# A change to a kernel

A Trainium2 kernel in raw Bass. Each change is traced through the code before it is run; then its result is given, and at the end why.

## The inputs

The reference program's inputs, by name, type and shape:

~~~text
L0_attn_x: float32 [4, 1024, 128]
L0_attn_Wq: float32 [128, 128]
L0_attn_bq: float32 [128]
L0_attn_Wk: float32 [128, 128]
L0_attn_bk: float32 [128]
L0_attn_Wv: float32 [128, 128]
L0_attn_bv: float32 [128]
L0_attn_Wo: float32 [128, 128]
L0_attn_bo: float32 [128]
L0_attn_rel_emb: float32 [32, 16]
L0_ffn_q_node_w: float32 [15, 128]
L0_ffn_q_node_b: float32 [15]
L0_ffn_q_w1: float32 [16, 128, 64]
L0_ffn_q_b1: float32 [16, 64]
L0_ffn_q_w2: float32 [16, 64, 128]
L0_ffn_q_b2: float32 [16, 128]
L0_ffn_k_node_w: float32 [15, 128]
L0_ffn_k_node_b: float32 [15]
L0_ffn_k_w1: float32 [16, 128, 64]
L0_ffn_k_b1: float32 [16, 64]
L0_ffn_k_w2: float32 [16, 64, 128]
L0_ffn_k_b2: float32 [16, 128]
L0_ffn_v_node_w: float32 [15, 128]
L0_ffn_v_node_b: float32 [15]
L0_ffn_v_w1: float32 [16, 128, 64]
L0_ffn_v_b1: float32 [16, 64]
L0_ffn_v_w2: float32 [16, 64, 128]
L0_ffn_v_b2: float32 [16, 128]
L1_attn_Wq: float32 [128, 128]
L1_attn_Wk: float32 [128, 128]
L1_attn_Wv: float32 [128, 128]
L1_ffn_W_r: float32 [128, 128]
L1_ffn_W_k: float32 [128, 128]
L1_ffn_W_v: float32 [128, 128]
L1_ffn_mu_r: float32 [128]
L1_ffn_mu_k: float32 [128]
~~~

## The kernel

This version passes the check below. Parts that the changes do not touch are left out, as marked.

~~~python
from contextlib import ExitStack
import concourse.bass as bass
from concourse import mybir
ALU = mybir.AluOpType
ACT = mybir.ActivationFunctionType
AXX = mybir.AxisListType.X
F32, F32R = mybir.dt.float32, mybir.dt.float32r
BF16 = mybir.dt.bfloat16
P = 128
B = 4
T = 1024
D = 128
HEADS = 16
HD = D // HEADS
NT = B * T // P
TPB = T // P
CH = 512
TPC = CH // P
CPB = T // CH
# ... lines 20 to 27 left out
NEAR = 2 * P
# ... lines 29 to 40 left out
PAIRS = 6
HALF = 64
PROWS = PAIRS * HD
SHIFTS = 2
# ... lines 45 to 50 left out
class Mem:
# ... lines 52 to 55 left out
    def ps(self, name, shape, dt=F32):
# ... lines 57 to 59 left out
class Norm:
# ... lines 61 to 65 left out
        self.inv, self.half = m.sb("inv", [P, 2, cols]), m.sb("half", [P, 2, cols])
# ... lines 67 to 71 left out
    def statistics(self, dve, c):
        j, at = c // self.group, c % self.group * TPC
# ... lines 74 to 76 left out
        for t in range(TPC):
            dve.bn_aggr(self.mv[:, j % 2, at + t, :], self.stats[:, c % 2, t, :]).then_inc(self.means_done, 1)
# ... lines 79 to 84 left out
    def refine(self, dve, j):
# ... lines 86 to 90 left out
        dve.reciprocal(r, self.root[:, u, :]).then_inc(self.inverted, 1)
        dve.wait_ge(self.inverted, j + 1)
        dve.scalar_tensor_tensor(t, r, -0.5, r, ALU.mult, ALU.mult).then_inc(self.halved, 1)
        dve.wait_ge(self.halved, j + 1)
        dve.tensor_tensor(t, t, self.var[:, u, :], ALU.mult).then_inc(self.scaled, 1)
        dve.wait_ge(self.scaled, j + 1)
        dve.scalar_tensor_tensor(r, t, 1.5, r, ALU.add, ALU.mult).then_inc(self.inv_ready, 1)
        dve.wait_ge(self.inv_ready, j + 1)
        dve.scalar_tensor_tensor(self.shift[:, u, :], self.mv[:, u, :, 0], -1.0, r, ALU.mult, ALU.mult).then_inc(self.shift_ready, 1)
    def apply(self, act, c):
        u, j, at = c % 2, c // self.group, c % self.group * TPC
# ... lines 102 to 113 left out
def project_heads(nc, m, g, w, hand, ins=None):
    first = ins is not None
# ... lines 116 to 120 left out
    psT = [m.ps(f"psT{u}", [P, CH]) for u in range(2)]
    psQK = [m.ps(f"psQK{u}", [P, 2, CH]) for u in range(2)]
    psV = [m.ps(f"psV{u}", [P, CH]) for u in range(2)]
    xnT_ready, qk_done, v_done, v_taken = m.sem("xnT_ready"), m.sem("qk_done"), m.sem("v_done"), m.sem("v_taken")
    hi_ready, rest_ready, mid_ready, lo_ready = m.sem("hi_ready"), m.sem("rest_ready"), m.sem("mid_ready"), m.sem("lo_ready")
    if first:
# ... lines 127 to 129 left out
        rel, onehot, erow = m.sb("rel", [BUCKETS, HEADS]), m.sb("onehot", [BUCKETS, ERW]), m.sb("erow", [HEADS, ERW])
# ... lines 131 to 139 left out
    def everyone(name):
# ... lines 141 to 144 left out
        return bass.AP(a.tensor, 0, [[0, P], [1, n]])
    def column(name):
        return ins[name].rearrange("(d o) -> d o", o=1)
    with nc.Block() as block:
        @block.sync
        def _(sp):
            def load_x(c):
                src = bass.AP(ins["L0_attn_x"].tensor, c * CH * D, [[D, P], [P * D, TPC], [1, D]])
                sp.dma_start(g["x"][:, c * TPC:(c + 1) * TPC, :], src).then_inc(x_loaded[c], 16)
            def opening():
# ... lines 155 to 170 left out
                sp.dma_start(g["masks"][HALF:P, :, :], g["masks"][0:HALF, :, :]).then_inc(masks_copied, 16)
                sp.wait_ge(erow_stored, 16)
                sp.dma_start(g["ebias"][:, :, :], bass.AP(g["erow_dram"].tensor, 1, [[1, P], [ERW, HEADS], [1, NEAR]])).then_inc(eb_loaded, 16)
                for f, nm in enumerate("qkv"):
                    sp.dma_start(g["node_b"][:, f * NODES:(f + 1) * NODES], everyone(f"L0_ffn_{nm}_node_b")).then_inc(later_loaded, 16)
                for i, name in enumerate(["L1_attn_Wq", "L1_attn_Wk", "L1_attn_Wv"]):
                    sp.dma_start(g["w_c"][:, i, :], ins[name]).then_inc(later_loaded, 16)
            def store(c, part, ready):
                sp.wait_ge(ready, 2 * c + 2)
                u = c % BUFS
                at = c // CPB * (PAIRS * P * T) + c % CPB * CH
                for i, (dst, (start, step, count)) in enumerate(((g["q_dram"], Q_PAIRS[part]), (g["k_dram"], K_PAIRS[part]))):
                    src = parts[u][:, i, part, :]
                    sp.dma_start(bass.AP(dst.tensor, at + start * P * T, [[T, P], [step * P * T, count], [1, CH]]),
                                 bass.AP(src.tensor, src.offset, [list(src.ap[0]), [0, count], [1, CH]])).then_inc(stored[u], 16)
# ... lines 186 to 204 left out
        def _(dve):
# ... lines 206 to 209 left out
            def rests(c):
                for i in range(2):
# ... lines 212 to 214 left out
                    if first:
                        ins_ = dve.scalar_tensor_tensor(rest[:, c % 2, i, :], psQK[c % 2][:, i, :], g["bias_qk"][:, i:i + 1],
                                                        parts[c % BUFS][:, i, 0, :], ALU.add, ALU.subtract)
                    else:
                        ins_ = dve.scalar_tensor_tensor(rest[:, c % 2, i, :], psQK[c % 2][:, i, :], HEAD_SCALE if i == 0 else 1.0,
                                                        parts[c % BUFS][:, i, 0, :], ALU.mult, ALU.subtract)
                    ins_.then_inc(rest_ready, 1)
            def values(c):
                dve.wait_ge(v_done, c + 1)
                v_all = g["v_all"][:, :, :, :].rearrange("p h (c t) e -> p c t h e", t=TPC)[:, c]
                vin = psV[c % 2][:, :].rearrange("p (t h e) -> p t h e", t=TPC, h=HEADS)
                if first:
                    bv = g["bv"][:, :]
                    bv = bass.AP(bv.tensor, bv.offset, [list(bv.ap[0]), [0, TPC], [HD, HEADS], [1, HD]])
# ... lines 229 to 235 left out
            if first:
                dve.wait_ge(erow_ready, 1)
                dve.memset(erow[:, NEAR + 1:ERW], 0.0).then_inc(erow_ready, 1)
# ... lines 239 to 250 left out
        def _(pool):
            if first:
# ... lines 253 to 255 left out
                pool.memset(g["masks"][:, :, :], 0.0).then_inc(made, 1)
# ... lines 257 to 260 left out
                pool.affine_select(out=g["tri"][:, :], in_=g["tri"][:, :], compare_op=ALU.is_ge, fill=0.0, base=0,
                                   pattern=[[1, NEAR]], channel_multiplier=-1).then_inc(made, 1)
                def choose(table, at, width, op, fill, base, step, down):
                    t = g["masks"][0:HALF, table, at:at + width]
                    pool.affine_select(out=t, in_=t, compare_op=op, fill=fill, base=base, pattern=[[step, width]],
# ... lines 266 to 269 left out
                for table, last in ((0, HALF - 1), (1, 0)):
                    choose(table, 0, P, ALU.not_equal, 1.0, 0, -1, 1)
                    choose(table, P, P, ALU.not_equal, 1.0, HALF, -1, 1)
# ... lines 273 to 275 left out
                    if table == 0:
                        choose(0, P, P, ALU.is_ge, 1.0, P * last - HALF, 1, -P)
                        choose(0, 2 * P, HALF, ALU.is_ge, NEG, 0, -1, 1)
                    else:
                        choose(1, 0, P, ALU.is_ge, 1.0, HALF - 1, -1, P)
                        choose(1, 2 * P, HALF, ALU.is_ge, NEG, 0, 1, -1)
                    choose(table, 2 * P, HALF, ALU.is_ge, NEG, alone[0], 0, alone[1])
            for t in hand.kS:
# ... lines 284 to 290 left out
            for c in range(NCH):
                if first:
                    bias(c)
                for i in range(2):
                    pool.wait_ge(mid_ready, 2 * c + i + 1)
                    p = parts[c % BUFS]
                    pool.tensor_tensor(p[:, i, 2, :], rest[:, c % 2, i, :], p[:, i, 1, :], ALU.subtract).then_inc(lo_ready, 1)
        @block.scalar
        def _(act):
# ... lines 300 to 316 left out
            if first:
                with nc.allow_non_contiguous_dma(reason="columns of biases, once"):
# ... lines 319 to 322 left out
                act.activation(erow[:, :], psV[1][0:HEADS, 0:ERW], ACT.Exp, scale=HEAD_SCALE).then_inc(erow_ready, 1)
# ... lines 324 to 345 left out
        def _(pe):
# ... lines 347 to 366 left out
            if first:
                pe.wait_ge(rel_loaded, 32)
                pe.matmul(psV[1][0:HEADS, 0:ERW], rel[:, :], onehot[:, :], start=True, stop=True).then_inc(bias_ready, 1)
# ... lines 370 to 384 left out
class Ring:
# ... lines 386 to 391 left out
    def rows(self, n):
        return 0 if n == 0 else self.index(n - 1, ROWS)
    def bank(self, i):
        return self.banks[i % len(self.banks)]
    def row(self, i):
        return HALF * (i % 2)
class Handed:
    SLOTS, STORES = 6, 2 * PARTS
    def __init__(self, m, g, buffers):
        self.g = g
        self.qS = [m.sb(f"qS{u}", [P, T], BF16) for u in range(self.SLOTS)]
        self.kS = [m.sb(f"kS{u}", [P, T], BF16) for u in range(self.SLOTS)]
        self.parts = [g["wide_raw"][:, u, :].rearrange("p (i r c) -> p i r c", i=2, r=PARTS) for u in range(buffers)]
        self.stored = [m.sem(f"stored{u}") for u in range(buffers)]
        self.cleared = m.sem("cleared")
        self.loaded = [m.sem(f"s_loaded{u}") for u in range(self.SLOTS)]
        self.o_stored = [m.sem(f"o_stored{p}") for p in range(2)]
    def wait_stored(self, sp, b):
        for c in range(b * CPB, (b + 1) * CPB):
            n = len(self.stored)
            sp.wait_ge(self.stored[c % n], 16 * self.STORES * (c // n + 1))
    def load(self, sp, n):
        u = n % self.SLOTS
        at = (n // HEADS) * PAIRS * P * T + (n % HEADS) * HD * T
        for tile, src in ((self.qS[u], self.g["q_dram"]), (self.kS[u], self.g["k_dram"])):
            for r in (0, HALF):
                sp.dma_start(tile[r:r + PROWS, :], bass.AP(src.tensor, at, [[P * T, PAIRS], [T, HD], [1, T]])).then_inc(self.loaded[u], 16)
    def store_heads(self, sp, n):
        p = n % 2
        sp.dma_start(bass.AP(self.g["o_dram"].tensor, n * (VW * T), [[2 * P, 4], [T, VW], [1, 2 * P]]), self.g["oT"][:, p, :]).then_inc(self.o_stored[p], 16)
    def wait_heads(self, sp, b):
        for p in range(2):
            sp.wait_ge(self.o_stored[p], 16 * (b + 1) * HEADS // 2)
def load_shifts(sp, tile, mrow, done):
    for r in (PROWS, HALF + PROWS):
        sp.dma_start(tile[r:r + SHIFTS, :].rearrange("s (q w) -> s q w", w=P), mrow[:, :]).then_inc(done, 16)
def attend_causal(nc, m, g, hand, gather):
    NG = HEADS * B
    BUFS = hand.SLOTS
    qS, kS, s_loaded, o_stored, oT = hand.qS, hand.kS, hand.loaded, hand.o_stored, g["oT"]
    PIECES = [[(0, 0, 512)], [(0, 512, 512)], [(1, 128, 512)], [(1, 640, 384), (7, 896, 128)], [(2, 256, 512)],
              [(2, 768, 256), (6, 768, 256)], [(3, 384, 512)], [(3, 896, 128), (5, 640, 384)], [(4, 512, 512)]]
    UNITS = len(PIECES)
# ... lines 435 to 446 stand in the diff
            for of, first, count in pieces:
                if of == kb and first <= qb * P < first + count:
                    return at + qb * P - first
                at += count
        raise AssertionError((kb, qb))
    def near_width(kb):
        return min(NEAR, T - kb * P)
    probs = [m.sb(f"probs{p}", [P, UNITS * CH]) for p in range(2)]
    v_ones = [m.sb(f"v_ones{v}", [P, TPB, VW]) for v in range(3)]
    mx = m.sb("mx", [P, 2, TPB])
    nm = m.sb("nm", [P, 2, SHIFTS, TPB], BF16)
    mrow = [m.sb(f"mrow{p}", [SHIFTS * TPB, P], BF16) for p in range(2)]
    psM = [m.ps(f"psM{i}", [P, T]) for i in range(2)]
    psS = [m.ps(f"psS{i}", [P, CH]) for i in range(3)]
    psO = m.ps("psO", [P, CH])
    ring = Ring(ORDER, NG, psS)
    pool_ready = m.sem("pool_ready")
    r_loaded = [m.sem(f"r_loaded{u}") for u in range(BUFS)]
    maxima_done, max_taken, block_taken = m.sem("maxima_done"), m.sem("max_taken"), m.sem("block_taken")
    nm_hi, nm_ready = m.sem("nm_hi"), m.sem("nm_ready")
    slot_done, slot_taken = m.sem("slot_done"), m.sem("slot_taken")
    near_done, v_staged = m.sem("near_done"), m.sem("v_staged")
    pv_done, o_taken = m.sem("pv_done"), m.sem("o_taken")
    with nc.Block() as block:
        @block.sync
        def _(sp):
            def load_s(n):
                u = n % BUFS
                if n >= BUFS:
                    sp.wait_ge(slot_done, ring.index(n - BUFS, UNITS - 1) + 1)
                if n % HEADS == 0:
                    hand.wait_stored(sp, n // HEADS)
                hand.load(sp, n)
            def load_r(n):
                sp.wait_ge(slot_taken, ring.rows(n) + 1)
                load_shifts(sp, qS[n % BUFS], mrow[n % 2], r_loaded[n % BUFS])
            def store_o(n):
                sp.wait_ge(o_taken, n + 1)
                hand.store_heads(sp, n)
            for n in range(EARLY, 4):
                load_s(n)
            sp.wait_ge(hand.cleared, BUFS)
            load_r(0)
            for n in range(NG):
                if n + 4 < NG:
                    load_s(n + 4)
                if n >= 2:
                    store_o(n - 2)
                if n + 1 < NG:
                    load_r(n + 1)
                if n > HEADS and n % HEADS == 4:
                    hand.wait_heads(sp, n // HEADS - 1)
                    gather.load_den(sp, n // HEADS - 1)
                if n > HEADS and n % HEADS == 6:
                    gather.load_num(sp, n // HEADS - 1)
            for b in range(B - 1):
                gather.store_inverse(sp, b)
            for b in range(B - 1):
                gather.load_inverse(sp, b)
            store_o(NG - 2)
            store_o(NG - 1)
        @block.vector
        def _(dve):
            for n in range(NG):
                p = n % 2
                for i, blocks in enumerate(MAXIMA):
                    dve.wait_ge(maxima_done, n * NM + i + 1)
                    at = 0
                    for qb in blocks:
# ... lines 516 to 535 stand in the diff
                pool.memset(v[:, :, :], 0.0).then_inc(pool_ready, 1)
            pool.wait_ge(pool_ready, len(v_ones))
            for v in v_ones:
                pool.memset(v[:, :, HD:2 * HD], 1.0).then_inc(pool_ready, 1)
            pool.wait_ge(pool_ready, 2 * len(v_ones))
            def stage_v(n):
                if n >= 3:
# ... lines 543 to 557 stand in the diff
        def _(act):
            def take_rows(n):
                act.wait_ge(slot_done, ring.rows(n) + 1)
                if n >= 2:
                    act.wait_ge(r_loaded[(n - 2) % BUFS], ((n - 2) // BUFS + 1) * 32)
                act.activation(mrow[n % 2][:, :], ring.bank(ring.rows(n))[0:SHIFTS * TPB, 0:P], ACT.Copy).then_inc(slot_taken, 1)
            def take_o(n):
                act.wait_ge(pv_done, n + 1)
                if n >= 2:
                    act.wait_ge(o_stored[n % 2], (n // 2) * 16)
                act.activation(oT[:, n % 2, :], psO[:, 0:2 * P], ACT.Copy).then_inc(o_taken, 1)
            take_rows(0)
            for n in range(NG):
                for slot in ORDER:
                    if slot == ROWS:
                        if n + 1 < NG:
                            take_rows(n + 1)
                        continue
                    i = ring.index(n, slot)
                    act.wait_ge(slot_done, i + 1)
                    if slot == 0 and n >= 2:
                        act.wait_ge(pv_done, n - 1)
                    act.activation(probs[n % 2][:, slot * CH:(slot + 1) * CH], ring.bank(i)[:, :], ACT.Exp).then_inc(slot_taken, 1)
                    if slot == 0 and n >= 2:
                        take_o(n - 2)
            take_o(NG - 2)
            take_o(NG - 1)
        @block.tensor
        def _(pe):
            def mask(out, r, table, stop=True):
                m2 = g["masks"][r:r + HALF, table, :]
                for half in range(2):
                    done = pe.matmul(out[:, half * HALF:(half + 1) * HALF], m2[:, half * P:(half + 1) * P], m2[:, 2 * P:2 * P + HALF],
                                     start=False, stop=stop and half == 1)
                return done
            def maxima(n, i):
                if n >= NG:
                    return
                u, k = n % BUFS, n * NM + i
                if k >= 2:
                    pe.wait_ge(max_taken, k - 1)
# ... lines 599 to 616 stand in the diff
                    return
                i = ring.rows(n)
                pe.wait_ge(nm_ready, n + 1)
                if i >= 3:
                    pe.wait_ge(slot_taken, i - 2)
                pe.matmul(ring.bank(i)[0:SHIFTS * TPB, 0:P], nm[:, n % 2, :, :].rearrange("p s q -> p (s q)"), g["identb"][:, :],
                          start=True, stop=True).then_inc(slot_done, 1)
            def scores(n, unit):
                i, u = ring.index(n, unit), n % BUFS
                if unit == 0:
                    pe.wait_ge(r_loaded[u], (n // BUFS + 1) * 32)
                if i >= 3:
                    pe.wait_ge(slot_taken, i - 2)
                ps, r = ring.bank(i), ring.row(i)
                at = 0
                for kb, first, count in PIECES[unit]:
                    diagonal = first == kb * P
                    last = pe.matmul(ps[:, at:at + count], kS[u][r:r + RROWS, kb * P:(kb + 1) * P], qS[u][r:r + RROWS, first:first + count],
                                     start=True, stop=not diagonal)
                    if diagonal:
                        last = mask(ps[:, at:at + P], r, 1)
                    at += count
                last.then_inc(slot_done, 1)
            def values(n, part):
                if n < 0:
# ... lines 642 to 650 stand in the diff
                    far = place(kb, TPB - 1 - c)
                    if kb <= c:
                        a = place(kb, c)
                        last = pe.matmul(out.rearrange("p (q w) -> p q w", w=P), v[:, kb, :],
                                         bass.AP(pr.tensor, a, [list(pr.ap[0]), [far - a, 2], [1, P]]),
                                         start=kb == 0, stop=(c, kb) in ENDS, tile_position=(0, c * VW))
                    else:
                        last = pe.matmul(out[:, P:2 * P], v[:, kb, :], pr[:, far:far + P],
                                         start=False, stop=(c, kb) in ENDS, tile_position=(0, c * VW))
                if part == 2:
                    last.then_inc(pv_done, 1)
            for i in range(NM):
                maxima(0, i)
# ... lines 664 to 687 stand in the diff
            values(NG - 1, 2)
def attend_full(nc, m, g, hand, gather):
    NG = HEADS * B
    BUFS = hand.SLOTS
    qS, kS, s_loaded, o_stored, oT = hand.qS, hand.kS, hand.loaded, hand.o_stored, g["oT"]
    ORDER = [(0, 0), (0, 1), (1, 0), (1, 1), (2, 0), (2, 1), (3, 0), (3, 1), ROWS, (4, 0), (4, 1), (5, 0), (5, 1), (6, 0), (6, 1), (7, 0), (7, 1)]
    probs = [m.sb(f"probs{p}", [P, TPB, T]) for p in range(2)]
    masked = [m.sb(f"masked{p}", [P, TPB, P]) for p in range(2)]
    v_ones = [m.sb(f"v_ones{v}", [P, TPB, VW]) for v in range(3)]
    spare = g["wide_raw"][:, 3, :].bitcast(F32)
    v_only = [spare[:, v * TPB * VW:(v + 1) * TPB * VW].rearrange("p (t w) -> p t w", w=VW) for v in range(3)]
    ones_only = m.sb("ones_only", [P, VW])
    mx = m.sb("mx", [P, 2, TPB])
    nm = m.sb("nm", [P, 2, SHIFTS, TPB], BF16)
    mrow = [m.sb(f"mrow{p}", [SHIFTS * TPB, P], BF16) for p in range(2)]
    psM = [m.ps(f"psM{i}", [P, T]) for i in range(2)]
    psS = [m.ps(f"psS{i}", [P, CH]) for i in range(3)]
    psO = m.ps("psO", [P, CH])
    ring = Ring(ORDER, NG, psS)
    pool_ready = m.sem("pool_ready")
    r_loaded = [m.sem(f"r_loaded{u}") for u in range(BUFS)]
    maxima_done, max_taken = m.sem("maxima_done"), m.sem("max_taken")
    nm_hi, nm_ready = m.sem("nm_hi"), m.sem("nm_ready")
    slot_done, slot_taken = m.sem("slot_done"), m.sem("slot_taken")
    near_done, v_staged = m.sem("near_done"), m.sem("v_staged")
    pv_done, o_taken = m.sem("pv_done"), m.sem("o_taken")
    with nc.Block() as block:
        @block.sync
        def _(sp):
            def load_s(n):
                u = n % BUFS
                if n >= BUFS:
                    sp.wait_ge(slot_done, ring.index(n - BUFS, (7, 1)) + 1)
                if n % HEADS == 0:
                    hand.wait_stored(sp, n // HEADS)
                hand.load(sp, n)
            def load_r(n):
                sp.wait_ge(slot_taken, ring.rows(n) + 1)
                load_shifts(sp, qS[n % BUFS], mrow[n % 2], r_loaded[n % BUFS])
# ... lines 727 to 733 left out
            for n in range(NG):
                if n + 4 < NG:
# ... lines 736 to 738 left out
                if n + 1 < NG:
                    load_r(n + 1)
                if n > HEADS and n % HEADS == 4:
                    hand.wait_heads(sp, n // HEADS - 1)
                    gather.load_den(sp, n // HEADS - 1)
                if n > HEADS and n % HEADS == 6:
                    gather.load_num(sp, n // HEADS - 1)
            for b in range(B - 1):
                gather.store_inverse(sp, b)
            for b in range(B - 1):
                gather.load_inverse(sp, b)
            store_o(NG - 2)
            store_o(NG - 1)
        @block.vector
        def _(dve):
            for n in range(NG):
                for k in range(TPB):
                    dve.wait_ge(maxima_done, n * TPB + k + 1)
                    if k == 0 and n >= 2:
                        dve.wait_ge(nm_ready, n - 1)
                    dve.tensor_reduce(mx[:, n % 2, k:k + 1], psM[k % 2][:, :], AXX, ALU.max, negate=True).then_inc(max_taken, 1)
            for b in range(B - 1):
                gather.reciprocal(dve, b)
        @block.gpsimd
        def _(pool):
# ... lines 764 to 771 left out
            def minus_maxima(n):
                p = n % 2
                pool.wait_ge(max_taken, (n + 1) * TPB)
                if n >= 2:
                    pool.wait_ge(slot_done, ring.rows(n - 2) + 1)
                pool.tensor_copy(nm[:, p, 0, :], mx[:, p, :]).then_inc(nm_hi, 1)
                pool.wait_ge(nm_hi, n + 1)
                pool.tensor_tensor(nm[:, p, 1, :], mx[:, p, :], nm[:, p, 0, :], ALU.subtract).then_inc(nm_ready, 1)
            def stage_v(n):
                if n >= 3:
                    pool.wait_ge(pv_done, n - 2)
                src = g["v_all"][:, n % HEADS, n // HEADS * TPB:(n // HEADS + 1) * TPB, :]
                pool.tensor_copy(v_ones[n % 3][:, :, 0:HD], src)
                pool.tensor_copy(v_only[n % 3][:, :, 0:HD], src).then_inc(v_staged, 1)
            minus_maxima(0)
            for n in range(NG):
                if n + 1 < NG:
                    minus_maxima(n + 1)
                stage_v(n)
                for kb in range(TPB):
                    pool.wait_ge(slot_taken, ring.index(n, (kb, kb * P // CH)) + 1)
                    pool.tensor_tensor(masked[n % 2][:, kb, :], probs[n % 2][:, kb, kb * P:(kb + 1) * P], g["tri"][:, 0:P],
                                       ALU.mult).then_inc(near_done, 1)
        @block.scalar
        def _(act):
            def take_rows(n):
                act.wait_ge(slot_done, ring.rows(n) + 1)
                if n >= 2:
                    act.wait_ge(r_loaded[(n - 2) % BUFS], ((n - 2) // BUFS + 1) * 32)
                act.activation(mrow[n % 2][:, :], ring.bank(ring.rows(n))[0:SHIFTS * TPB, 0:P], ACT.Copy).then_inc(slot_taken, 1)
# ... lines 802 to 807 left out
            for n in range(NG):
                for slot in ORDER:
                    if slot == ROWS:
                        if n + 1 < NG:
                            take_rows(n + 1)
                        continue
                    kb, h = slot
                    i = ring.index(n, slot)
                    act.wait_ge(slot_done, i + 1)
                    if slot == (0, 0) and n >= 2:
                        act.wait_ge(pv_done, n - 1)
                    act.activation(probs[n % 2][:, kb, h * CH:(h + 1) * CH], ring.bank(i)[:, :], ACT.Exp).then_inc(slot_taken, 1)
                    if slot == (0, 0) and n >= 2:
                        take_o(n - 2)
            take_o(NG - 2)
            take_o(NG - 1)
        @block.tensor
        def _(pe):
            def maxima(n, k):
                if n >= NG:
                    return
                u, i = n % BUFS, n * TPB + k
                if i >= 2:
                    pe.wait_ge(max_taken, i - 1)
                if k == 0:
                    pe.wait_ge(s_loaded[u], (n // BUFS + 1) * 64)
                for h in range(2):
                    r = HALF * h
                    last = pe.matmul(psM[k % 2][:, h * CH:(h + 1) * CH], qS[u][r:r + PROWS, k * P:(k + 1) * P], kS[u][r:r + PROWS, h * CH:(h + 1) * CH],
                                     start=True, stop=True)
                last.then_inc(maxima_done, 1)
            def rows(n):
                if n >= NG:
                    return
                i = ring.rows(n)
                pe.wait_ge(nm_ready, n + 1)
                if i >= 3:
                    pe.wait_ge(slot_taken, i - 2)
                pe.matmul(ring.bank(i)[0:SHIFTS * TPB, 0:P], nm[:, n % 2, :, :].rearrange("p s q -> p (s q)"), g["identb"][:, :],
                          start=True, stop=True).then_inc(slot_done, 1)
            def scores(n, kb, h):
                i, u = ring.index(n, (kb, h)), n % BUFS
                r = ring.row(i)
# ... lines 851 to 854 left out
                pe.matmul(ring.bank(i)[:, :], kS[u][r:r + RROWS, kb * P:(kb + 1) * P], qS[u][r:r + RROWS, h * CH:(h + 1) * CH],
                          start=True, stop=True).then_inc(slot_done, 1)
            def values(n, kb):
# ... lines 858 to 860 left out
                if kb == 0:
# ... lines 862 to 864 left out
                    pe.wait_ge(near_done, (n + 1) * TPB)
                pr = probs[p][:, kb, :].rearrange("p (q w) -> p q w", w=P)
                for c in range(4):
                    out = psO[c * VW:(c + 1) * VW, 0:2 * P]
                    b = TPB - 1 - c
                    both = pr[:, c:b + 1:b - c, :]
# ... lines 871 to 873 left out
                    elif kb == 0:
                        pe.matmul(out.rearrange("p (q w) -> p q w", w=P), ones_only[:, :], both, start=True, stop=False, tile_position=(0, c * VW))
                        pe.matmul(out[:, P:2 * P], v_only[v][:, kb, :], pr[:, b, :], start=False, stop=False, tile_position=(0, c * VW))
                    else:
                        pe.matmul(out[:, 0:P], ones_only[:, :], pr[:, c, :], start=False, stop=False, tile_position=(0, c * VW))
                        pe.matmul(out[:, P:2 * P], v_ones[v][:, kb, :], pr[:, b, :], start=False, stop=False, tile_position=(0, c * VW))
                if kb in (3, 7):
                    half = kb // 4
                    for c in range(4):
                        qb = TPB - 1 - c if half else c
                        last = pe.matmul(psO[c * VW:(c + 1) * VW, half * P:(half + 1) * P], v_only[v][:, qb, :], masked[p][:, qb, :],
                                         start=False, stop=half == 1, tile_position=(0, c * VW))
                    if half:
                        last.then_inc(pv_done, 1)
            for k in range(TPB):
                maxima(0, k)
            rows(0)
            for k in range(TPB):
                maxima(1, k)
            maxima(2, 0)
            maxima(2, 1)
            for n in range(NG):
                scores(n, 0, 0)
                scores(n, 0, 1)
                maxima(n + 2, 2)
                maxima(n + 2, 3)
# ... lines 900 to 905 left out
                maxima(n + 2, 4)
# ... lines 907 to 909 left out
                maxima(n + 2, 5)
                values(n - 1, 3)
                rows(n + 1)
                scores(n, 4, 0)
                maxima(n + 2, 6)
# ... lines 915 to 917 left out
                maxima(n + 2, 7)
                scores(n, 5, 1)
                scores(n, 6, 0)
                maxima(n + 3, 0)
# ... lines 922 to 926 left out
                maxima(n + 3, 1)
                values(n - 1, 7)
            for kb in range(TPB):
                values(NG - 1, kb)
class Gather:
# ... lines 932 to 940 left out
    def reciprocal(self, dve, b):
        dve.wait_ge(self.den_loaded[b], 16)
        dve.reciprocal(self.rden[:, b, :], self.den[:, b, :]).then_inc(self.rden_ready, 1)
    def divide(self, pool, c, att):
# ... lines 945 to 948 left out
        at, step = (0, 2 * P) if c % CPB == 0 else ((TPC - 1) * 2 * P + P, -2 * P)
        num, inv = (bass.AP(t.tensor, t.offset + b * T + at, [list(t.ap[0]), [step, TPC], [1, P]]) for t in (self.num, self.inv))
        pool.tensor_tensor(att.rearrange("p (t w) -> p t w", w=P), num, inv, ALU.mult).then_inc(self.att_ready, 1)
    def load_den(self, sp, b):
        o = self.g["o_dram"].tensor
        sp.dma_start(self.den[:, b, :], bass.AP(o, (b * HEADS * VW + HD) * T, [[VW * T, HEADS], [P, TPB], [1, P]])).then_inc(self.den_loaded[b], 16)
    def load_num(self, sp, b):
        o = self.g["o_dram"].tensor
        sp.dma_start(self.num[:, b * T:(b + 1) * T], bass.AP(o, b * HEADS * VW * T, [[VW * T, HEADS], [T, HD], [1, T]])).then_inc(self.num_loaded[b], 16)
    def store_inverse(self, sp, b):
        r = self.g["r_dram"].tensor
        sp.wait_ge(self.rden_ready, b + 1)
        sp.dma_start(bass.AP(r, b * HEADS * T, [[P, P], [1, P]]), self.rden[:, b, :]).then_inc(self.rden_stored[b], 16)
    def load_inverse(self, sp, b):
        r = self.g["r_dram"].tensor
        sp.wait_ge(self.rden_stored[b], 16)
        sp.dma_start(self.inv[:, b * T:(b + 1) * T], bass.AP(r, b * HEADS * T, [[T, HEADS], [0, HD], [1, T]])).then_inc(self.inv_loaded[b], 16)
def add_projected(nc, m, g, hand, gather, ins):
# ... lines 967 to 977 left out
    psY = [m.ps(f"psY{u}", [P, TPC, D]) for u in range(2)]
    psT = [m.ps(f"psT{u}", [P, CH]) for u in range(2)]
    psN = [m.ps(f"psN{u}", [P, TPC, NN]) for u in range(2)]
    psL = [m.ps(f"psL{u}", [P, CH], BF16) for u in range(2)]
# ... lines 982 to 991 left out
    with nc.Block() as block:
        @block.sync
        def _(sp):
            def load_weights(f):
                nm = "qkv"[f]
                sp.dma_start(g["w1"][:, f, :].rearrange("d (l h) -> d l h", l=LEAVES), ins[f"L0_ffn_{nm}_w1"].rearrange("l d h -> d l h")).then_inc(w_loaded[f], 16)
                sp.dma_start(g["w2"][:, f, :, :], ins[f"L0_ffn_{nm}_w2"].rearrange("(m l) h o -> (l h) m o", l=2)).then_inc(w_loaded[f], 16)
# ... lines 999 to 1002 left out
            gather.load_den(sp, B - 1)
            gather.load_num(sp, B - 1)
            load_weights(0)
            gather.store_inverse(sp, B - 1)
# ... lines 1007 to 1010 left out
            gather.load_inverse(sp, B - 1)
            load_weights(1)
            load_weights(2)
            with nc.allow_non_contiguous_dma(reason="columns of biases, once"):
                for f, nm in enumerate("qkv"):
                    sp.dma_start(g["b1"][:, f, :], ins[f"L0_ffn_{nm}_b1"].rearrange("(m l) h -> (l h) m", l=2)).then_inc(columns_loaded, 16)
# ... lines 1017 to 1021 left out
        def _(pool):
# ... lines 1023 to 1026 left out
            def low_part(c):
                pool.wait_ge(high_ready, c + 1)
                toks = slice(c * CH, (c + 1) * CH)
                pool.tensor_tensor(g["x_lo"][:, toks], xnT[:, c % 2, :], g["x_hi"][:, toks].bitcast(F32), ALU.subtract).then_inc(low_done, 1)
# ... lines 1031 to 1036 left out
            def split_second_bias():
                pool.wait_ge(b2_loaded, 32 * FF)
                for i in range(PARTS):
# ... lines 1040 to 1042 left out
                    if i < PARTS - 1:
                        pool.tensor_tensor(b2d[:, :, :], src[:, :, :], b2s[:, i, :, :], ALU.subtract).then_inc(b2_low, 1)
                        pool.wait_ge(b2_low, i + 1)
                pool.memset(g["b2p"][0:SELROW, 1, :, :], 0.0).then_inc(b2p_done, 1)
                for i, (rows, at, part) in enumerate(((slice(0, SELROW), 0, 0), (slice(SELROW, P), 0, 1), (slice(SELROW, P), 1, 2))):
                    pool.wait_ge(b2p_done, i + 1)
                    pool.tensor_copy(g["b2p"][rows, at, :, :], b2s[rows, part, :, :]).then_inc(b2p_done, 1)
# ... lines 1050 to 1062 left out
        def _(dve):
# ... lines 1064 to 1069 left out
            def route(c):
# ... lines 1071 to 1086 left out
                dve.tensor_tensor(children(way[0][:, :, :]), reached(taken, 2 * NODES, 2), turns(1), ALU.mult).then_inc(way_ready[0], 1)
# ... lines 1088 to 1090 left out
                dve.tensor_tensor(children(way[1][:, :, :]), reached(way[0][:, :, :], 4, 4), turns(2), ALU.mult).then_inc(way_ready[1], 1)
# ... lines 1092 to 1095 left out
                dve.tensor_tensor(leaf, reached(way[1][:, :, :], 8, 8), turns(3), ALU.mult).then_inc(sel_ready, 1)
# ... lines 1097 to 1136 left out
        def _(pe):
            def project(c):
                pe.wait_ge(gather.att_ready, c + 1)
# ... lines 1140 to 1177 left out
def trees(nc, m, g):
    NH, NT_, NM, NP = 4, 3, 3, 5
# ... lines 1180 to 1195 left out
    chosen_loaded = [m.sem(f"chosen_loaded{i}") for i in range(NM)]
    w_hi, w_lo = m.sem("w_hi"), m.sem("w_lo")
    v_turned, v_taken = m.sem("v_turned"), m.sem("v_taken")
    with nc.Block() as block:
        @block.sync
        def _(sp):
            for d in range(2 * CHUNKS):
                if d >= NM:
                    sp.wait_ge(hid_ready, (d - NM + 1) * HALF_HID)
# ... lines 1205 to 1207 left out
                for side in range(2):
                    src = bass.AP(g["sel_dram"].tensor, (f * LEAVES + 2 * i + side) * (B * T) + k * CH, [[0, LW], [2 * B * T, HALF_HID], [1, CH]])
                    sp.dma_start(chosen[d % NM][side * LW:(side + 1) * LW, :, :], src).then_inc(chosen_loaded[d % NM], 16)
        @block.gpsimd
        def _(pool):
            for f in range(1, FF):
# ... lines 1214 to 1216 left out
                for k in range(2):
# ... lines 1218 to 1221 left out
                    pool.tensor_tensor(lo[:, :], src, hi[:, :].bitcast(F32), ALU.subtract).then_inc(w_lo, 1)
        @block.tensor
        def _(pe):
            def hidden(n):
# ... lines 1226 to 1228 left out
                toks, rows = slice(k * CH, (k + 1) * CH), slice(i * P, (i + 1) * P)
# ... lines 1230 to 1233 left out
                ps = psH[n % NP]
                pe.matmul(ps[:, :], w1_hi[:, rows], g["x_hi"][:, toks], start=True, stop=False)
                pe.matmul(ps[:, :], w1_hi[:, rows], g["x_lo"][:, toks], start=False, stop=False)
                pe.matmul(ps[:, :], w1_lo[:, rows], g["x_hi"][:, toks], start=False, stop=True).then_inc(hidden_done, 1)
            def output(n):
# ... lines 1239 to 1241 left out
                rows = slice(i * P, (i + 1) * P)
                ps = psO[c % 2]
# ... lines 1244 to 1252 left out
                pe.matmul(ps[:, :], w2_hi[:, rows], hid_lo[n % NH][:, :], start=False, stop=i == HID - 1).then_inc(used, 1)
# ... lines 1254 to 1296 left out
        def _(dve):
            def choose(n):
# ... lines 1299 to 1301 left out
                if e == 0:
                    dve.wait_ge(chosen_loaded[d % NM], (d // NM + 1) * 32)
# ... lines 1304 to 1306 left out
                dve.scalar_tensor_tensor(hid[n % NT_][:, :], psH[n % NP][:, :], g["b1"][:, f, i:i + 1], chosen[d % NM][:, e, :],
                                         ALU.add, ALU.mult).then_inc(hid_ready, 1)
            def low(n):
# ... lines 1310 to 1312 left out
                dve.scalar_tensor_tensor(hid_lo[n % NH][:, :], hid[n % NT_][:, :], 0.0, hid_hi[n % NH][:, :].bitcast(F32),
                                         ALU.max, ALU.subtract).then_inc(lo_ready, 1)
# ... lines 1315 to 1320 left out
def attend_wide(nc, m, g):
    SC = float(D) ** -0.5
    qs = m.sb("qs", [P, T])
    probs = [m.sb(f"probs{i}", [P, T]) for i in range(2)]
    turned = [m.sb(f"turned{i}", [P, T]) for i in range(2)]
    mx, nmx, den, rden = m.sb("mx", [P, 2]), m.sb("nmx", [P, 2]), m.sb("den", [P, 2]), m.sb("rden", [P, 2])
# ... lines 1327 to 1329 left out
    q_staged, scored, max_taken, shift_ready = m.sem("q_staged"), m.sem("scored"), m.sem("max_taken"), m.sem("shift_ready")
# ... lines 1331 to 1336 left out
    with nc.Block() as block:
# ... lines 1338 to 1380 left out
        def _(pool):
            def body(b, first):
                if not first:
                    pool.wait_ge(scored, b * TPB)
                pool.tensor_copy(qs[:, :], g["qkT"][:, 0, bass.ds(b * T, T)]).then_inc(q_staged, 1)
            batches(pool, body)
        @block.vector
        def _(dve):
            def body(b, first):
                def shift(qb):
# ... lines 1391 to 1393 left out
                    dve.tensor_reduce(mx[:, p:p + 1], psS[p][:, :], AXX, ALU.max).then_inc(max_taken, 1)
                    dve.wait_ge(max_taken, n + 1)
                    if not first or qb >= 2:
                        dve.wait_ge(exp_done, n - 1)
                    dve.tensor_scalar(nmx[:, p:p + 1], mx[:, p:p + 1], -SC, None, ALU.mult).then_inc(shift_ready, 1)
# ... lines 1399 to 1402 left out
                def finish(qb):
# ... lines 1404 to 1407 left out
                    dve.reciprocal(rden[:, p:p + 1], den[:, p:p + 1]).then_inc(rden_ready, 1)
                    dve.wait_ge(rden_ready, n + 1)
                    dve.wait_ge(valued, n + 1)
                    dve.scalar_tensor_tensor(g["x"][:, b * TPB + qb, :], psY[:, 0:D], rden[:, p:p + 1], g["x"][:, b * TPB + qb, :],
                                             ALU.mult, ALU.add).then_inc(added, 1)
# ... lines 1413 to 1442 left out
def finish_layers(nc, m, g, hand, gather, out):
# ... lines 1444 to 1464 left out
    with nc.Block() as block:
# ... lines 1466 to 1479 left out
        def _(pool):
# ... lines 1481 to 1484 left out
            def squares(c):
# ... lines 1486 to 1489 left out
                pool.tensor_tensor(kact[:, u, :], krelu[:, u, :], krelu[:, u, :], ALU.mult).then_inc(kact_ready, 1)
# ... lines 1491 to 1497 left out
            def earlier_r(c):
                b, at = span(c)
# ... lines 1500 to 1505 left out
                pool.tensor_scalar(prev[:, c % 2, 0, :], xT[:, b, at:at + CH], omm[:, 0:1], None, ALU.mult).then_inc(prev_r_ready, 1)
# ... lines 1507 to 1521 left out
        def _(dve):
# ... lines 1523 to 1538 left out
            def gated_values(c):
# ... lines 1540 to 1544 left out
                dve.tensor_tensor(gated[:, u, :], psV[u][:, :], gate[:, u, :], ALU.mult).then_inc(gated_ready, 1)
            dve.tensor_scalar(omm[:, :], g["mu"][:, :], -1.0, 1.0, ALU.mult, ALU.add).then_inc(mu_ready, 1)
# ... lines 1547 to 1563 left out
        def _(act):
            def turned(c):
                b, at = span(c)
                act.wait_ge(norm.xn_turned, c + 1)
                act.activation(xT[:, b, 1 + at:1 + at + CH], psT[:, :], ACT.Copy).then_inc(xT_ready, 1)
            def earlier_k(c):
                b, at = span(c)
# ... lines 1571 to 1576 left out
                act.activation(prev[:, c % 2, 1, :], xT[:, b, at:at + CH], ACT.Copy, scale=omm[:, 1:2]).then_inc(prev_k_ready, 1)
# ... lines 1578 to 1604 left out
        def _(pe):
            def untransposed(c):
                pe.wait_ge(gather.att_ready, c + 1)
# ... lines 1608 to 1652 left out
def build(nc, ins, out, phases=99):
    ctx = ExitStack()
    with ctx:
# ... lines 1656 to 1687 left out
        with nc.cleanup_on_exit():
            with ExitStack() as one:
                m1 = Mem(nc, one, "one")
                g["ebias"] = m1.sb("ebias", [P, HEADS, NEAR])
                hand, gather = Handed(m1, g, 4), Gather(m1, g)
# ... lines 1693 to 1697 left out
            with ExitStack() as two:
                m2 = Mem(nc, two, "two")
# ... lines 1700 to 1704 left out
        with nc.cleanup_on_exit(), ExitStack() as three:
            m3 = Mem(nc, three, "three")
            hand, gather = Handed(m3, g, 3), Gather(m3, g)
# ... lines 1708 to 1742 left out
~~~

## The check

Each version is built for the chip and then run in the instruction-level simulator with its race detector on. The run must end, and the outputs must be finite and agree with the reference within bounds. A version can fail by a data race, a semaphore race, a deadlock, NaN or inf, wrong values, a read of memory that it has not written, or a refusal by the build. The simulator fills memory that was never written with NaN and refuses most reads of bytes that still belong to an earlier tile.

## Change 1, to the kernel above

~~~diff
--- before.py
+++ after.py
@@ -435,12 +435,12 @@
     ORDER = [0, 1, 2, 3, ROWS, 4, 5, 6, 7, 8]
     MAXIMA = [(7,), (0, 6), (1, 5), (2, 4), (3,)]
     NM = len(MAXIMA)
-    NEAR_ORDER = [0, 1, 7, 2, 6, 3, 5, 4]
-    NEAR_AFTER = [0, 2, 3, 4, 5, 6, 7, 8]
-    VALUES = [[(0, 0), (1, 0), (2, 0), (3, 0), (0, 1), (1, 1), (2, 1), (3, 1), (0, 2), (1, 2), (2, 3), (3, 4), (0, 3)],
-              [(0, 4), (1, 3), (2, 2), (3, 2), (0, 5), (1, 4)],
-              [(0, 6), (1, 5), (2, 4), (3, 3), (0, 7), (1, 6), (2, 5)]]
-    ENDS = VALUES[2][-4:]
+    NEARS = [((0, 1), 2), ((7,), 3), ((6,), 5), ((2, 3), 6), ((5, 4), 8)]
+    NEAR_FIRST = 4
+    VALUES = [[(0, 0), (1, 0), (2, 0), (3, 0), (0, 1), (1, 1), (2, 1), (3, 1), (0, 2)],
+              [(1, 2), (2, 2), (3, 2), (0, 3), (1, 3), (2, 3), (3, 4), (0, 4), (1, 4), (0, 5)],
+              [(2, 4), (3, 3), (0, 6), (1, 5), (2, 5), (0, 7), (1, 6)]]
+    ENDS = [(3, 3), (2, 5), (0, 7), (1, 6)]
     def place(kb, qb):
         for unit, pieces in enumerate(PIECES):
             at = unit * CH
@@ -516,20 +516,11 @@
                         if i == 0 and n >= 2:
                             dve.wait_ge(nm_ready, n - 1)
                         w = (qb + 1) * P
-                        last = dve.tensor_reduce(mx[:, p, qb:qb + 1], psM[(n * NM + i) % 2][:, at:at + w], AXX, ALU.max)
+                        last = dve.tensor_reduce(mx[:, p, qb:qb + 1], psM[(n * NM + i) % 2][:, at:at + w], AXX, ALU.max, negate=True)
                         if qb != blocks[-1]:
                             last.then_inc(block_taken, 1)
                         at += w
                     last.then_inc(max_taken, 1)
-                dve.wait_ge(max_taken, (n + 1) * NM)
-                dve.wait_ge(block_taken, (n + 1) * (TPB - NM))
-                if n >= 2:
-                    dve.wait_ge(slot_done, ring.rows(n - 2) + 1)
-                dve.tensor_scalar(nm[:, p, 0, :], mx[:, p, :], -1.0, None, ALU.mult).then_inc(nm_hi, 1)
-                dve.wait_ge(nm_hi, n + 1)
-                dve.scalar_tensor_tensor(nm[:, p, 1, :], mx[:, p, :], -1.0, nm[:, p, 0, :], ALU.mult, ALU.subtract).then_inc(nm_ready, 1)
-            for b in range(B - 1):
-                gather.reciprocal(dve, b)
         @block.gpsimd
         def _(pool):
             for v in v_ones:
@@ -543,15 +534,31 @@
                     pool.wait_ge(pv_done, n - 2)
                 src = g["v_all"][:, n % HEADS, n // HEADS * TPB:(n // HEADS + 1) * TPB, :]
                 pool.tensor_copy(v_ones[n % 3][:, :, 0:HD], src).then_inc(v_staged, 1)
+            def minus_maxima(n):
+                p = n % 2
+                pool.wait_ge(max_taken, (n + 1) * NM)
+                pool.wait_ge(block_taken, (n + 1) * (TPB - NM))
+                if n >= 2:
+                    pool.wait_ge(slot_done, ring.rows(n - 2) + 1)
+                pool.tensor_copy(nm[:, p, 0, :], mx[:, p, :]).then_inc(nm_hi, 1)
+                pool.wait_ge(nm_hi, n + 1)
+                pool.tensor_tensor(nm[:, p, 1, :], mx[:, p, :], nm[:, p, 0, :], ALU.subtract).then_inc(nm_ready, 1)
+            def weight(n, blocks):
+                pr, eb, w = probs[n % 2][:, :], g["ebias"][:, n % HEADS, :], near_width(blocks[0])
+                a = place(blocks[0], blocks[0])
+                step = place(blocks[-1], blocks[-1]) - a
+                at = bass.AP(pr.tensor, a, [list(pr.ap[0]), [step, len(blocks)], [1, w]])
+                by = bass.AP(eb.tensor, eb.offset + NEAR - 1, [list(eb.ap[0]), [0, len(blocks)], [-1, w]])
+                pool.tensor_tensor(at, at, by, ALU.mult).then_inc(near_done, 1)
             stage_v(0)
+            minus_maxima(0)
+            minus_maxima(1)
             for n in range(NG):
-                pr = probs[n % 2]
-                for kb, unit in zip(NEAR_ORDER, NEAR_AFTER):
+                for blocks, unit in NEARS:
                     pool.wait_ge(slot_taken, ring.index(n, unit) + 1)
-                    a, w = place(kb, kb), near_width(kb)
-                    eb = g["ebias"][:, n % HEADS, :]
-                    pool.tensor_tensor(pr[:, a:a + w], pr[:, a:a + w], bass.AP(eb.tensor, eb.offset + NEAR - 1, [list(eb.ap[0]), [-1, w]]),
-                                       ALU.mult).then_inc(near_done, 1)
+                    weight(n, blocks)
+                if n + 2 < NG:
+                    minus_maxima(n + 2)
                 if n + 1 < NG:
                     stage_v(n + 1)
         @block.scalar
@@ -599,18 +606,28 @@
                 if i == 0:
                     pe.wait_ge(s_loaded[u], (n // BUFS + 1) * 64)
                 ps = psM[k % 2]
-                at = 0
+                runs, ends, at = ([], []), [], 0
                 for qb in MAXIMA[i]:
                     w = (qb + 1) * P
                     for bank in range(2):
                         a, z = max(at, bank * CH), min(at + w, (bank + 1) * CH)
-                        if a >= z:
-                            continue
-                        r, ends = HALF * bank, z == at + w
-                        last = pe.matmul(ps[:, a:z], qS[u][r:r + PROWS, qb * P:(qb + 1) * P], kS[u][r:r + PROWS, a - at:z - at], start=True, stop=not ends)
-                        if ends:
-                            last = mask(ps[:, z - P:z], r, 0)
+                        if a < z:
+                            runs[bank].append((qb, a, z, a - at))
                     at += w
+                    ends.append(at)
+                for j in range(max(len(of) for of in runs)):
+                    for bank in range(2):
+                        if j < len(runs[bank]):
+                            qb, a, z, first = runs[bank][j]
+                            r = HALF * bank
+                            pe.matmul(ps[:, a:z], qS[u][r:r + PROWS, qb * P:(qb + 1) * P], kS[u][r:r + PROWS, first:first + z - a],
+                                      start=j == 0, stop=j + 1 == len(runs[bank]) and (bank + 1) * CH not in [-(-e // CH) * CH for e in ends])
+                for half in range(2):
+                    for z in ends:
+                        r, at = HALF * ((z - 1) // CH), z - P + half * HALF
+                        m2, later = g["masks"][r:r + HALF, 0, :], [e for e in ends if z < e <= -(-z // CH) * CH]
+                        last = pe.matmul(ps[:, at:at + HALF], m2[:, half * P:(half + 1) * P], m2[:, 2 * P:2 * P + HALF], start=False,
+                                         stop=half == 1 and not later)
                 last.then_inc(maxima_done, 1)
             def rows(n):
                 if n >= NG:
@@ -642,9 +659,11 @@
                     return
                 if part == 0:
                     pe.wait_ge(v_staged, n + 1)
-                    pe.wait_ge(near_done, (n + 1) * TPB)
+                    pe.wait_ge(near_done, n * len(NEARS) + NEAR_FIRST)
                     if n > 0:
                         pe.wait_ge(o_taken, n)
+                if part == 1:
+                    pe.wait_ge(near_done, (n + 1) * len(NEARS))
                 pr, v = probs[n % 2][:, :], v_ones[n % 3]
                 for c, kb in VALUES[part]:
                     out = psO[c * VW:(c + 1) * VW, 0:2 * P]
@@ -664,24 +683,26 @@
             rows(0)
             for i in range(NM):
                 maxima(1, i)
+            maxima(2, 0)
+            maxima(2, 1)
             for n in range(NG):
                 scores(n, 0)
                 scores(n, 1)
-                maxima(n + 2, 0)
-                maxima(n + 2, 1)
+                maxima(n + 2, 2)
+                maxima(n + 2, 3)
                 scores(n, 2)
                 scores(n, 3)
+                rows(n + 1)
                 values(n - 1, 0)
-                rows(n + 1)
                 scores(n, 4)
-                maxima(n + 2, 2)
+                maxima(n + 2, 4)
                 scores(n, 5)
                 scores(n, 6)
-                maxima(n + 2, 3)
+                maxima(n + 3, 0)
                 values(n - 1, 1)
                 scores(n, 7)
                 scores(n, 8)
-                maxima(n + 2, 4)
+                maxima(n + 3, 1)
                 values(n - 1, 2)
             values(NG - 1, 0)
             values(NG - 1, 1)
~~~

### Trace

1. Hunks in order.
 - Hunk 1: `NEAR_ORDER`/`NEAR_AFTER` become `NEARS` (five groups) and `NEAR_FIRST = 4`; `VALUES` and `ENDS` are regrouped. Touches probs columns and psO.
 - Hunk 2, vector: the reduction gets `negate=True`. Removed are the waits on max_taken, block_taken, slot_done and nm_hi, both writes of nm, and the loop `for b in range(B - 1): gather.reciprocal(dve, b)`.
 - Hunk 3, gpsimd: adds `minus_maxima` (mx, nm, nm_hi, nm_ready), run two heads ahead, and `weight` (probs, ebias, near_done).
 - Hunk 4, tensor: `maxima` issues the bank 0 and bank 1 runs alternately, then all masks (psM).
 - Hunk 5: `values` waits on near_done in two stages.
 - Hunk 6: PE order; maxima run further ahead and rows(n+1) comes before values(n-1, 0).

2. Does `NEARS` address the right columns? place(0,0)=0 and place(1,1)=1024 give step 1024, width 256, after unit 2. place(7,7)=3*512+384=1920, width 128, after unit 3. place(6,6)=2560+256=2816, after unit 5. place(2,2)=2048 and place(3,3)=3072 give step 1024, after unit 6. place(5,5)=3584+128=3712 and place(4,4)=4096 give step 384, width 256, after unit 8. All lie inside 9*512=4608, and every unit read is at or before the one waited for by `pool.wait_ge(slot_taken, ring.index(n, unit) + 1)`. The operands are SBUF, which GpSimd may use. Closed.

3. Do the `VALUES` cover the same pairs? Old 13+6+7=26; new 9+10+7=26. Per c the new list has c=0: kb 0..7, c=1: 0..6, c=2: 0..5, c=3: 0..4, the same as the old one. The last entry for each c in part 2 is (3,3), (2,5), (0,7), (1,6), which equals `ENDS`. `start=kb == 0` still comes first for each c and clears only its own 32-partition quadrant of psO. Closed.

4. Is the first-stage wait enough? Part 0 uses kb 0 and 1, plus (0,2), whose only block is far, q=7. near_done >= n*5+4 covers groups (0,1), (7), (6), (2,3). Part 1 first touches kb 4 and 5, after `pe.wait_ge(near_done, (n + 1) * len(NEARS))`. For n=0 the values are 4, then 5; for n=63 they are 319, then 320, and 64*5=320 increments exist. Closed. Exp of n=2 into probs[0] waits pv_done >= 1, and values(0) waited for all five weights, so the reuse is ordered.

5. `maxima` banks. MAXIMA[0]=(7,): runs (0,512) on rows 0 and (512,1024) on rows 64, in different banks. (0,6): bank 0 has 0..128 with start, then 128..512 with start False; bank 1 has 512..1024 with start. Is the start=False write onto old data? The first matmul clears the bits of the whole 2 KiB bank, by the PSUM page of the Trainium skill, so the second overwrites. (3,): bank 0 only, `runs[1]` empty, guarded by `if j < len(runs[bank])`. Mask rows: z=1024 gives r=64, z=128, 256, 384 or 512 gives r=0. Each bank therefore sees one row tile only, so two row tiles never write one bank. `later` is empty in every case, since no two ends share a bank, and stop falls on half 1. Closed.

6. psM and mx reuse. maxima(2,0) has k=10 and waits max_taken >= 9, so k=8 in the same buffer has been read. A block's partial reductions precede the last one in DVE program order, and the last one counts max_taken; this is the printed protocol and DVE is a strict FIFO. Vector at n=2 waits nm_ready >= 1, raised by minus_maxima(0), whose second instruction is the last reader of mx[:,0,:]. In the other direction the pool waits max_taken >= (n+1)*5 and block_taken >= (n+1)*3, that is 5 and 3 for n=0. Closed.

7. nm. minus_maxima(2) overwrites slot 0 and waits slot_done >= rows(0)+1, so the PE has read it. The low part waits `nm_hi, n + 1` after the copy. Signs: mx now holds the negated maximum, so the copy gives the high part and mx minus high gives the low part, equal in value to the old -1.0 forms. Closed.

8. Can the new order lock? PE trip n issues rows(n+1), needing nm_ready >= n+2, from minus_maxima(n+1), placed in pool trip n-1 after its unit 8 weight (prologue for n=0). That needs maxima(n+1,4), issued by PE in trip n-1. Trip 0: minus_maxima(1) needs the maxima of head 1, issued before the loop. Last: trip 61 makes minus_maxima(63) and rows(63) comes in trip 62. maxima(n+3,0) needs load_s(n+3), which SP issues in its trip n-1, or before its loop for head 3; maxima(n+3,0) for n=61 returns by `if n >= NG`. No cycle among PE, Pool, Act and DVE.

9. Waits that go with the removed block. SP after its head loop still runs `for b in range(B - 1): gather.store_inverse(sp, b)`, and that method does `sp.wait_ge(self.rden_ready, b + 1)`. The increment is in `dve.reciprocal(self.rden[:, b, :], self.den[:, b, :]).then_inc(self.rden_ready, 1)`, inside `Gather.reciprocal`. Who calls it now in attend_causal? The vector body consists of the n loop, ending with `last.then_inc(max_taken, 1)`, and then `@block.gpsimd`. Pool, Act and PE bodies are printed with the diff and contain no such call. The hunk header, 20 old lines against 11 new, agrees with nine lines gone, these two among them.

10. Values at the wait. SP passes its trips: load_den(0) at n=20, load_den(1) at n=36, load_den(2) at n=52, none of which waits for rden_ready. After n=63 it meets store_inverse(0): rden_ready is 0, the wait asks 1. Can a later block supply it? The vector part of add_projected has its opening lines left out. Even if the vector engine ran on past the block and raised rden_ready once for batch B-1, store_inverse(1) would ask for 2 with 1 present. Through the block's end SP cannot pass at all, so the gather.store_inverse(sp, B - 1) of the next phase is not reached either.

11. Does anything earlier stop the run? store_o(62) and store_o(63) lie after the stuck wait. Act's take_o(62) needs o_stored[0] >= 31*16, reached by store_o(60) in trip 62; take_o(63) needs store_o(61), in trip 63. So the other engines finish the phase and only SP is left hanging. No race appeared in steps 4 to 8.

12. Weighing. The missing producer of rden_ready is certain on every schedule and nothing printed replaces it; attend_full keeps its own copy of the call, which cannot help the causal phase. The restructured maxima, weights and values close. The forecast is a hang of the sync engine at store_inverse(0), waiting for rden_ready >= 1.

Verdict before the run: it deadlocks (chance of passing: 3 in 100).

### Result

The version deadlocked.

~~~text
DeadlockException: Deadlock detected!
simulate(): machine quiescent with 5 timeline(s) still parked — deadlock:
  Core 0: PL waits for ACT, ACT waits for PL.
  The program has branches, so an instruction said to be still to come may never run.
  Core 0: PL is stuck at I-11908 (EventSemaphore, just before kernel.py:1694): barrier_Pool_Activation_PE_DVE_SP_gather (Sem96) is 3 and must be >= 4. ACT I-11912 (Drain, just before kernel.py:1143) would add 1, but comes 1 instruction after I-11900, where ACT is stuck; 60 more instructions would add to it.
  Core 0: ACT is stuck at I-11900 (EventSemaphore, just after kernel.py:575): barrier_Pool_Activation_PE_DVE_SP_release (Sem97) is 0 and must be >= 1. PL I-11909 (EventSemaphore, just before kernel.py:1694) would add 4, but comes 1 instruction after I-11908, where PL is stuck; 15 more instructions would add to it.
  Core 0: DVE is stuck at I-11904 (EventSemaphore, just after kernel.py:519): barrier_Pool_Activation_PE_DVE_SP_release (Sem97) is 0 and must be >= 1. PL I-11909 (EventSemaphore, just before kernel.py:1694) would add 4, but comes 1 instruction after I-11908, where PL is stuck; 15 more instructions would add to it.
  Core 0: SP is stuck at I-1514 (DMACopy, kernel.py:982): one_rden_ready (Sem129) is 0 and must be >= 1. DVE I-12063 (Reciprocal, kernel.py:964) would add 1, but comes 23 instructions after I-11904, where DVE is stuck.
  ... the rest is left out
~~~

## Trying a fix

Steps 9 and 10 found this fault. SP's line, I-1514 at one_rden_ready 0 against 1, is `store_inverse(0)`; the add it names, DVE I-12063, comes after the barrier on which DVE is parked. PL, ACT and DVE only wait for the block's end. The message is cut.

~~~diff
--- before.py
+++ after.py
@@ -522,4 +522,6 @@
                         at += w
                     last.then_inc(max_taken, 1)
+            for b in range(B - 1):
+                gather.reciprocal(dve, b)
         @block.gpsimd
         def _(pool):
~~~

Three reciprocals after the vector engine's head loop raise rden_ready to 3, which meets the waits for 1, 2 and 3. They wait for den_loaded, whose loads SP issues in trips 20, 36 and 52, before the first store_inverse, so no cycle forms. No memory is added. The negated maxima and the Pool work stay as changed. What remains is a race or a wrong value in the later phases that the hang hid; steps 4 to 8 leave little room for one. Chance of passing: 92 in 100.

The patched version passed the check.

The run confirms that three increments of `rden_ready` for SP's three waits end the hang, and no fault hidden behind it appeared; the patched version was not run on a chip. The patch cures the fault and gives up no part of the change: it restores only the two lines, after the vector loop as before. The calls could also stand inside that loop, once their `den` loads can complete. The run tested the change's other hunks together, so none is proven alone.

## Why change 1 failed

The deciding rule comes from the code: a wait needs its increment to be reachable without first passing that wait. Before the change, the vector engine made these three increments inside the same block, after its head loop, so SP could pass its stores and reach the block's end. The calls also compute `rden`, which the DMA stores. By the code a chip would hang as well: the wait cannot be met on any timing.

The trace in hindsight. The forecast before the run was right, and by the real cause. Step 9 decided it by matching the deleted loop to the surviving `store_inverse` wait, and step 10 gave the values at that wait.

Step 11 is false where it says "only SP is left hanging": the message counts 5 parked timelines. The others had finished their phase work but stood at the block-end barrier.

Step 10 rightly held that a later block's increment would not help. The result shows such an increment, placed after the barrier at which DVE is stuck.

The patched version keeps the new maxima, weights and values and passes, so closing them in steps 2 to 8 agrees with it.

To carry over. When a change moves an engine's work elsewhere and deletes the block, list every increment the deleted lines made, including calls into helper classes. For each one, check that every surviving wait on that semaphore still reaches its count from increments that can run before the wait is passed. An increment behind a barrier that the waiting engine has yet to reach does not count.
